# A change to a kernel

A Trainium2 kernel in raw Bass. Each change is traced through the code before it is run; then its result is given, and at the end why.

## The inputs

From the reference program:

~~~python
kernel_name = 'mk_decoder_preln_d1_seqx_r4_6d44ad'
~~~

The reference program's inputs, by name, type and shape:

~~~text
x: float32 [8, 512, 512]
ctx_1024: float32 [8, 64, 256]
mask_BxS2_bf1: bool [8, 64]
L0_attn_Wq: float32 [16, 512, 32]
L0_attn_bq: float32 [16, 32]
L0_attn_Wk: float32 [16, 512, 32]
L0_attn_bk: float32 [16, 32]
L0_attn_Wv: float32 [16, 512, 32]
L0_attn_bv: float32 [16, 32]
L0_attn_Wo: float32 [512, 512]
L0_attn_bo: float32 [512]
L0_xattn_Wq: float32 [512, 2048]
L0_xattn_Wk: float32 [256, 1024]
L0_xattn_Wv: float32 [256, 1024]
L0_xattn_Wo: float32 [2048, 512]
L0_ffn_A: float32 [8, 64, 512]
L0_ffn_Bw: float32 [8, 512, 64]
L0_ffn_Wg: float32 [8, 512]
~~~

## The kernel

This version passes the check below. Parts that the changes do not touch are left out, as marked.

~~~python
import concourse.bass as bass
from concourse import mybir
from concourse.alu_op_type import AluOpType as ALU
from contextlib import ExitStack
F32 = mybir.dt.float32
F32R = mybir.dt.float32r
F16 = mybir.dt.float16
BF16 = mybir.dt.bfloat16
U8 = mybir.dt.uint8
ACT = mybir.ActivationFunctionType
AX = mybir.AxisListType.X
P = 128
B, T, D = 8, 512, 512
TT = T // P
KT = D // P
H, HD = 16, D // 16
QUADS = H * HD // P
HQ = H // QUADS
XH, XG, XD = 16, 8, 128
S = 64
DC = 256
CT = DC // P
E, R = 8, 64
# ... lines 24 to 26 left out
def raw(ap):
    return ap.bitcast(F32)
def product(nc, out, lhs, rhs, start, stop):
    pairs = [(lhs[0], rhs[0]), (lhs[0], rhs[1]), (lhs[1], rhs[0])]
    for n, (a, b) in enumerate(pairs):
        last = nc.tensor.matmul(out, a, b, start=start and n == 0, stop=stop and n == 2)
    return last
def wait_all(engine, *waits):
    values = [v if isinstance(v, int) else engine.snap(v) for _, v in waits]
    for (sem, _), v in zip(waits, values):
        engine.wait_ge(sem, v)
def cross_products(nc, w_group, ctx_t, m_dram, vw_dram, w_self, self_split):
# ... lines 39 to 42 left out
    USES, BANKS = 2 + HH * KT + BP * HH, 6
    assert USES % BANKS == 0
    BS = B * S
    with ExitStack() as ctx:
        def sb(name, shape, dt):
            return ctx.enter_context(nc.sbuf_tensor("c_" + name, shape, dt))
        def sem(name):
            return ctx.enter_context(nc.semaphore("c_" + name))
# ... lines 51 to 53 left out
        w_hi, w_lo = (sb(f"w_{n}", [P, 2, COLS], F32R) for n in ("hi", "lo"))
# ... lines 55 to 59 left out
        bank = [ctx.enter_context(nc.psum_tensor(f"c_bank{n}", [P, 512], F32)) for n in range(BANKS)]
# ... lines 61 to 151 left out
        def _(dve):
            dve.wait_ge(ctx_hi_ready, 1)
            nc.vector.tensor_tensor(c_lo[:, :, :], c_raw[:, :, :], raw(c_hi[:, :, :]), ALU.subtract).then_inc(ctx_lo_ready, 1)
            def group(n, par):
                for kv in range(2):
                    dve.wait_ge(kv_hi_ready, n * 2 + kv + 1)
                    nc.vector.scalar_tensor_tensor(kv_lo[:, par, kv, :], bank[kv][:, :], XD ** -0.5 if kv == 0 else 1.0,
                                                   raw(kv_hi[:, par, kv, :]), ALU.mult, ALU.subtract)\
                        .then_inc(kv_lo_ready, 1)
                dve.wait_ge(m_stored, n * 16 + 16)
                for u in range(3, 2 + HH * KT, 2):
                    h, t = divmod(u - 2, KT)
                    dve.wait_ge(bank_full, n * USES + u + 1)
                    nc.vector.tensor_copy(m_out[:, :, t, h, :], bank[u % BANKS][:, :].rearrange("p (b s) -> p b s", b=B))\
                        .then_inc(m_by_dve, 1)
                dve.wait_ge(vw_stored, n * 64 + 64)
                for u in range(3 + HH * KT, USES, 2):
                    bp, h = divmod(u - 2 - HH * KT, HH)
                    dve.wait_ge(bank_full, n * USES + u + 1)
                    nc.vector.tensor_copy(vw_out[:, bp, h, :], bank[u % BANKS][:, :]).then_inc(vw_by_dve, 1)
            def split_self(k):
                dve.wait_ge(ws_hi_ready, 2 * k + 2)
                nc.vector.scalar_tensor_tensor(ws_lo[:, k, 0:D], ws_raw[:, k, 0:D], HD ** -0.5, raw(ws_hi[:, k, 0:D]),
                                               ALU.mult, ALU.subtract).then_inc(ws_lo_ready, 1)
                nc.vector.tensor_tensor(ws_lo[:, k, D:], ws_raw[:, k, D:], raw(ws_hi[:, k, D:]), ALU.subtract).then_inc(ws_lo_ready, 1)
            with dve.Fori(0, XG // 2 - 1) as i:
# ... lines 178 to 186 left out
        def _(pe):
            pe.wait_ge(ctx_lo_ready, 1)
            def group(n, par, first):
                pe.wait_ge(w_lo_ready, n + 1)
                def drained(u):
                    before, m = (u - BANKS, n) if u >= BANKS else (u - BANKS + USES, n - 1)
                    if u < BANKS and first:
                        return
                    if before < 2:
                        pe.wait_ge(kv_lo_ready, m * 2 + before + 1)
                    elif before < 2 + HH * KT:
                        pe.wait_ge((m_by_act, m_by_dve)[before % 2], m * 4 + (before - 2) // 2 + 1)
                    else:
                        pe.wait_ge((vw_by_act, vw_by_dve)[before % 2], m * 4 + (before - 2 - HH * KT) // 2 + 1)
                for kv, kind in enumerate("kv"):
                    drained(kv)
                    for t in range(CT):
                        last = product(nc, bank[kv][:, :], [wslice(w, par, kind)[:, t, :] for w in (w_hi, w_lo)],
                                       [c[:, t, :] for c in (c_hi, c_lo)], t == 0, t == CT - 1)
                    last.then_inc(bank_full, 1)
                pe.wait_ge(kv_lo_ready, n * 2 + 1)
                for u in range(2, 2 + HH * KT):
                    h, t = divmod(u - 2, KT)
                    drained(u)
                    product(nc, bank[u % BANKS][:, :], [wslice(w, par, "q")[:, h, t * P:(t + 1) * P] for w in (w_hi, w_lo)],
                            [k[:, par, 0, :] for k in (kv_hi, kv_lo)], True, True).then_inc(bank_full, 1)
                pe.wait_ge(kv_lo_ready, n * 2 + 2)
                for u in range(2 + HH * KT, USES):
                    bp, h = divmod(u - 2 - HH * KT, HH)
                    drained(u)
                    product(nc, bank[u % BANKS][:, :], [v[:, par, 1, bp * P:(bp + 1) * P] for v in (kv_hi, kv_lo)],
                            [wslice(w, par, "o")[:, h, :] for w in (w_hi, w_lo)], True, True).then_inc(bank_full, 1)
            group(0, 0, True)
            group(1, 1, False)
            with pe.Fori(1, XG // 2) as i:
                group(i * 2, 0, False)
                group(i * 2 + 1, 1, False)
def units_of_batch():
    out = []
    for q in range(QUADS):
        for i in range(TT):
            step = max(1, TT // (i + 1)) if i < 2 else 1
            step = min(step, HQ)
# ... lines 230 to 260 stand in the diff
    ENDS = [q * TT + i if heads[-1] == HQ - 1 else None for q, i, heads in UNITS]
    with ExitStack() as ctx:
        def sb(name, shape, dt):
            return ctx.enter_context(nc.sbuf_tensor("a_" + name, shape, dt))
        def pb(name):
            return ctx.enter_context(nc.psum_tensor("a_" + name, [P, 512], F32))
        def sem(name):
            return ctx.enter_context(nc.semaphore("a_" + name))
        w_hi, w_lo = self_split
        bias = sb("bias", [P, 3, QUADS], F32)
        bias_q = sb("bias_q", [P, QUADS], F32)
        bo_all = sb("bo_all", [P, D], F32)
        ident = sb("ident", [P, P], F32)
# ... lines 274 to 277 left out
        x_in = sb("x_in", [P, TT, D], F32)
        x_res = sb("x_res", [P, TT, D], F32)
        stats = sb("stats", [P, TT, 6], F32)
        moments = sb("moments", [P, TT, 2], F32)
        beat = sb("beat", [P, TT], F32)
        var_eps = sb("var_eps", [P, TT], F32)
        rstd = sb("rstd", [P, TT], F32)
# ... lines 285 to 291 stand in the diff
        v = sb("v", [P, TT, H, 3, HD], BF16)
        neg_max = sb("neg_max", [P, GROUPS * HQ], F32)
        sums = sb("sums", [P, GROUPS * HQ], F32)
        probs = sb("probs", [P, 2, T], F32)
        pt_hi, pt_lo = (sb(f"pt_{n}", [P, 2, T], F16) for n in ("hi", "lo"))
        y_sum = sb("y_sum", [P, 2, P], F32)
        y_rec = sb("y_rec", [P, 2, HQ], F32)
        y = sb("y", [P, TT, D], F32)
        gemm = [pb(f"gemm{n}") for n in range(2)]
        score = [pb(f"score{n}") for n in range(2)]
# ... lines 302 to 308 stand in the diff
        qk_hi_ready = sem("qk_hi_ready")
        stacked = [sem(f"stacked{n}") for n in range(2)]
        v1_ready, v2_ready, v_ready = sem("v1_ready"), sem("v2_ready"), sem("v_ready")
        score_full, max_ready, probs_ready = sem("score_full"), sem("max_ready"), sem("probs_ready")
        turned_full, pt_hi_ready, pt_ready = sem("turned_full"), sem("pt_hi_ready"), sem("pt_ready")
        y_full, y_summed, y_ready = sem("y_full"), sem("y_summed"), sem("y_ready")
        yt_hi_ready = sem("yt_hi_ready")
# ... lines 316 to 371 stand in the diff
            nc.gpsimd.memset(ident[:, :], 0.0).then_inc(consts_pool, 1)
            nc.gpsimd.memset(causal[:, :], 0.0).then_inc(consts_pool, 1)
            nc.gpsimd.memset(minus_half[:, :], -0.5).then_inc(consts_pool, 1)
            pool.wait_ge(consts_pool, 3)
            nc.gpsimd.affine_select(out=ident[:, :], in_=ident[:, :], compare_op=ALU.not_equal, fill=1.0,
                                    base=0, pattern=[[-1, P]], channel_multiplier=1).then_inc(consts_pool, 1)
            nc.gpsimd.affine_select(out=causal[:, :], in_=causal[:, :], compare_op=ALU.is_ge, fill=MASKED,
                                    base=0, pattern=[[-1, P]], channel_multiplier=1).then_inc(consts_pool, 1)
            pool.wait_ge(small_loaded, 32)
# ... lines 381 to 417 stand in the diff
                elif kind == "yt":
# ... lines 419 to 477 stand in the diff
            dve.wait_ge(consts_pool, 5)
            nc.vector.tensor_copy(ident_bf[:, :], ident[:, :]).then_inc(consts_ready, 1)
            nc.vector.tensor_copy(causal_bf[:, :], causal[:, :]).then_inc(consts_ready, 1)
            dve.wait_ge(small_loaded, 32)
            nc.vector.tensor_scalar(bias_q[:, :], bias[:, 0, :], HD ** -0.5, None, ALU.mult).then_inc(consts_ready, 1)
            dve.wait_ge(consts_ready, 3)
            def ln_stats(b, t):
                dve.wait_ge(x_loaded, b * 16 + 16)
                nc.vector.bn_stats(stats[:, t, :], x_in[:, t, :]).then_inc(stats_ready, 1)
            def ln_moments(b, t):
                dve.wait_ge(stats_ready, b * TT + t + 1)
                nc.vector.memset(beat[:, t:t + 1], 0.0).then_inc(moments_ready, 1)
                nc.vector.bn_aggr(moments[:, t, :], stats[:, t, :]).then_inc(moments_ready, 1)
            def ln_variance(b):
                dve.wait_ge(moments_ready, 2 * (b * TT + TT))
                nc.vector.tensor_scalar(var_eps[:, :], moments[:, :, 1], EPS, None, ALU.add).then_inc(var_ready, 1)
            def ln_normalise(b, t):
# ... lines 495 to 505 stand in the diff
                    ins = nc.vector.scalar_tensor_tensor(yt_lo[:, n, :], bank[:, :], bias[:, 2, n:n + 1], raw(yt_hi[:, n, :]),
# ... lines 507 to 523 stand in the diff
            def row_max(b, n):
                q, i, heads = UNITS[n]
                width, k = (i + 1) * P, len(heads)
                c = (q * TT + i) * HQ + heads[0]
# ... lines 528 to 583 stand in the diff
                ln_moments(0, t)
# ... lines 585 to 628 stand in the diff
                    pe.wait_ge(stacked[q % 2], (b * 2 + q // 2 + 1) * STACK_DMAS)
                width = (i + 1) * P
                st = stack[q % 2]
                for k, j in enumerate(heads):
                    at = k * width
                    nc.tensor.matmul(score[n % 2][:, at:at + width], st[:, 0, j, i * P:(i + 1) * P], st[:, 1, j, 0:width],
                                     start=True, stop=False)
# ... lines 636 to 697 stand in the diff
    PAIRS = HS // P
    MW = XG * KT * 2 * S
    assert MW == XG * D
    def neighbour(b, t, d):
        bb, tt = b + (t + d) // TT, (t + d) % TT
        if isinstance(b, int) and not 0 <= bb < B:
            return None
        return bb, tt, bb * TT + tt
    with ExitStack() as ctx:
        def sb(name, shape, dt):
            return ctx.enter_context(nc.sbuf_tensor("b_" + name, shape, dt))
        def pb(name, shape=(P, 512)):
            return ctx.enter_context(nc.psum_tensor("b_" + name, list(shape), F32))
        def sem(name):
            return ctx.enter_context(nc.semaphore("b_" + name))
# ... lines 713 to 719 left out
        ident = sb("ident", [P, P], F32)
# ... lines 721 to 723 left out
        mask_u8 = sb("mask_u8", [P, B * S], U8)
        mask_f = sb("mask_f", [P, B * S], F32)
        mask_add = sb("mask_add", [P, B, S], BF16)
        any_key = sb("any_key", [P, B], F32)
# ... lines 728 to 734 left out
        row_max = sb("row_max", [P, XH], F32)
# ... lines 736 to 738 left out
        probs = sb("probs", [P, XH, S], F32)
        pt_hi, pt_lo = (sb(f"pt_{n}", [P, PAIRS, P], F32R) for n in ("hi", "lo"))
# ... lines 741 to 751 left out
        turn = [pb(f"turn{n}") for n in range(2)]
        score = pb("score", (P, 2, 512))
# ... lines 754 to 759 left out
        MC = MW // M_CHUNKS
# ... lines 761 to 767 left out
        xn_ready = {k: sem(f"xn{k}_ready") for k in (2, 3)}
# ... lines 769 to 771 left out
        pt_full, pt_hi_ready, pt_ready = sem("pt_full"), sem("pt_hi_ready"), sem("pt_ready")
        score_full, max_ready, shifted, exp_ready = sem("score_full"), sem("max_ready"), sem("shifted"), sem("exp_ready")
        sum_ready, inv_ready, scale_ready, probs_ready = sem("sum_ready"), sem("inv_ready"), sem("scale_ready"), sem("probs_ready")
# ... lines 775 to 780 left out
        def run(engine, step, before=None):
# ... lines 782 to 1149 left out
    x1_dram = nc.dram_tensor("x1_dram", [B, T, D], F32, kind="Internal").ap()
# ... lines 1151 to 1162 left out
    heads = [np.asarray(w).transpose(1, 0, 2).reshape(D, H * HD) for w in (L0_attn_Wq, L0_attn_Wk, L0_attn_Wv)]
# ... lines 1164 to 1183 left out
~~~

## The check

Each version is built for the chip and then run in the instruction-level simulator with its race detector on. The run must end, and the outputs must be finite and agree with the reference within bounds. A version can fail by a data race, a semaphore race, a deadlock, NaN or inf, wrong values, a read of memory that it has not written, or a refusal by the build. The simulator fills memory that was never written with NaN and refuses most reads of bytes that still belong to an earlier tile.

## Change 1, to the kernel above

~~~diff
--- before.py
+++ after.py
@@ -230,31 +230,27 @@
             for j in range(0, HQ, step):
                 out.append((q, i, list(range(j, j + step))))
     return out
-def products_beside(more):
-    def at(quad, m):
-        return quad * NU // QUADS + m
-    NU = len(units_of_batch())
-    steps = [[] for _ in range(NU)]
-    def qk(quad, part, first):
-        for k in range(KT):
-            steps[first + k].append(("qk", 2 * quad + part, k))
-    for quad in range(2):
-        qk(quad + 2, 0, at(quad, 0))
-        qk(quad + 2, 1, at(quad, KT))
-    if more:
-        for k in range(KT):
-            steps[at(2, k)].append(("xt", k, None))
-        qk(0, 0, at(2, KT))
-        qk(0, 1, at(2, 2 * KT))
-        qk(1, 0, at(3, 1))
-        qk(1, 1, at(3, KT + 2))
-    steps[at(3, KT + 1)].append(("yt", 0, None))
-    steps[at(3, 10)].append(("yt", 1, None))
-    return steps
+STEPS = {"xt": 1, "yt": 1, "qk": KT, "v": 2 * KT, "o": KT}
+def beside_units(uses):
+    units = len(units_of_batch()) // 2
+    passes = {"xt": 4, "yt": 4, "qk": 3, "v": 1.5, "o": 3}
+    steps = [(kind, n, k) for kind, n in uses for k in range(STEPS[kind])]
+    out, done, total = [[] for _ in range(units)], 0, sum(passes[kind] for kind, _, _ in steps)
+    unit, completed = 0, -1
+    for kind, n, k in steps:
+        unit = max(unit, int(done / total * (units - 1)))
+        if k == STEPS[kind] - 1:
+            unit = max(unit, completed + 1)
+            completed = unit
+        out[unit].append((kind, n, k))
+        done += passes[kind]
+    assert not out[-1]
+    return out
 def self_attention(nc, x, self_split, bias_self, bo, x1_dram):
     UNITS = units_of_batch()
     NU = len(UNITS)
     PQ = NU // QUADS
+    HU = NU // 2
     GROUPS = QUADS * TT
     V3 = 3 * HD
     WQ, WK, WV, WO = (n * D for n in range(4))
@@ -285,7 +281,7 @@
         xn = sb("xn", [P, TT, D], F32)
         xt_hi, xt_lo = (sb(f"xt_{n}", [P, KT, T], F32R) for n in ("hi", "lo"))
         yt_hi, yt_lo = (sb(f"yt_{n}", [P, QUADS, T], F32R) for n in ("hi", "lo"))
-        qk = sb("qk", [P, 4, T], F32R)
+        qk = [sb(f"qk{n}", [P, 4, T], F32R) for n in range(2)]
         Q_LO, Q_HI, K_HI, K_LO = range(4)
         stack = [sb(f"stack{n}", [3 * HD, 2, HQ, T], F32R) for n in range(2)]
         v_rest = sb("v_rest", [P, 2, D], F32)
@@ -302,7 +298,7 @@
         turned = [pb(f"turned{n}") for n in range(2)]
         out_y = [pb(f"out_y{n}") for n in range(2)]
         small_loaded, consts_pool, consts_ready = sem("small_loaded"), sem("consts_pool"), sem("consts_ready")
-        x_loaded, x_res_ready = sem("x_loaded"), sem("x_res_ready")
+        x_loaded, x_res_loaded, x_res_ready = sem("x_loaded"), sem("x_res_loaded"), sem("x_res_ready")
         var_ready, rstd_ready, xn_ready = sem("var_ready"), sem("rstd_ready"), sem("xn_ready")
         gemm_full, gemm_drained = sem("gemm_full"), sem("gemm_drained")
         xt_hi_ready = sem("xt_hi_ready")
@@ -316,56 +312,93 @@
         x1_stored = sem("x1_stored")
         stats_ready, moments_ready = sem("stats_ready"), sem("moments_ready")
         block = ctx.enter_context(nc.Block())
-        BESIDE = {more: products_beside(more) for more in (True, False)}
-        FIRST_USES = [("xt", k) for k in range(KT)] + [("qk", 0), ("qk", 1)] + [("v", t) for t in range(TT)] + [("qk", 2), ("qk", 3)]
-        USES = {more: [(kind, n) for steps in BESIDE[more] for kind, n, k in steps if k in (None, KT - 1)]
-                + [("yt", 2)] + ([("v", t) for t in range(TT)] if more else []) + [("yt", 3)] + [("o", t) for t in range(TT)]
-                for more in (True, False)}
-        G_ALL = len(USES[True])
-        assert G_ALL % 2 == 0 and len(FIRST_USES) % 2 == 0
-        def use_of(b, more, kind, n):
-            if b is None:
-                u = FIRST_USES.index((kind, n))
-                return u, gemm[u % 2]
-            u = USES[more].index((kind, n))
-            return b * G_ALL + len(FIRST_USES) + u, gemm[u % 2]
+        LATE = ([("xt", k) for k in range(KT)] + [("yt", 0), ("yt", 1), ("qk", 0), ("qk", 1), ("v", 0), ("v", 1),
+                                                  ("yt", 2), ("qk", 2), ("qk", 3)])
+        EARLY = [("v", 2), ("v", 3), ("yt", 3), ("qk", 4), ("qk", 5)] + [("o", t) for t in range(TT)] + [("qk", 6), ("qk", 7)]
+        AHEAD = [("xt", k) for k in range(KT)] + [("qk", 0), ("qk", 1), ("v", 0), ("v", 1), ("qk", 2), ("qk", 3)]
+        late, early = beside_units(LATE), beside_units(EARLY)
+        def only(steps, wanted):
+            return [[step for step in unit if wanted(step[0])] for unit in steps]
+        BESIDE = {"first": only(early, lambda kind: kind not in ("yt", "o")), "late": late, "early": early,
+                  "last": only(late, lambda kind: kind == "yt")}
+        def completed(steps):
+            return [(kind, n) for unit in steps for kind, n, k in unit if k == STEPS[kind] - 1]
+        USES = {"first": AHEAD + completed(BESIDE["first"]), "loop": completed(late) + completed(early),
+                "last": completed(BESIDE["last"]) + [("yt", 3)] + [("o", t) for t in range(TT)]}
+        FIRST, G_ALL = len(USES["first"]), len(USES["loop"])
+        assert G_ALL % 2 == 0 and FIRST % 2 == 0
+        for steps in (late, early):
+            ends = [m for m, unit in enumerate(steps) for kind, n, k in unit if kind == "qk" and n % 2 and k == KT - 1]
+            assert all(m + 1 + 2 >= (j + 1) * PQ - 1 for j, m in enumerate(ends))
+        def use_of(it, kind, n):
+            table = "first" if it is None else "last" if isinstance(it, int) and it == B - 1 else "loop"
+            u = USES[table].index((kind, n))
+            return (u if it is None else it * G_ALL + FIRST + u), gemm[u % 2]
         def drained(use):
             return use + 3
+        def values(u, part):
+            half, pair = divmod(u, 2)
+            return v[:, pair * 2:pair * 2 + 2, half * H // 2:(half + 1) * H // 2, part, :]
+        def rest(u):
+            return v_rest[:, u % 2, :].rearrange("p (t h d) -> p t h d", t=2, d=HD)
+        def next_batch(it):
+            return 0 if it is None else it + 1
+        def unit_at(b, n):
+            d = -1 if n < 0 else n // NU
+            if isinstance(b, int) and not 0 <= b + d < B:
+                return None
+            return b + d, n - d * NU
+        def halves(engine, half):
+            half(0, 0, None, BESIDE["first"], True)
+            with engine.Fori(0, B - 2) as b:
+                half(b, HU, b, BESIDE["late"], True)
+                half(b + 1, 0, b, BESIDE["early"], True)
+            half(B - 2, HU, B - 2, BESIDE["late"], False)
+            half(B - 1, 0, B - 2, BESIDE["early"], False)
+            half(B - 1, HU, B - 1, BESIDE["last"], False)
         STACK_DMAS = 16 * 3 * HQ
         @block.sync
         def _(sp):
             def load_x(b):
                 sp.dma_start(x_in[:, :, :], x[bass.ds(b, 1)].rearrange("b (t p) c -> p (b t) c", p=P)).then_inc(x_loaded, 16)
-            def stack_quad(b, q, it, more):
-                sp.wait_ge(gemm_drained, drained(use_of(it, more, "qk", 2 * q + 1)[0]))
+            def stack_quad(b, q, it):
+                sp.wait_ge(gemm_drained, drained(use_of(it, "qk", 2 * q + 1)[0]))
                 st = stack[q % 2]
                 for j in range(HQ):
                     rows = slice(j * HD, (j + 1) * HD)
                     for r, (of_q, of_k) in enumerate([(Q_HI, K_HI), (Q_HI, K_LO), (Q_LO, K_HI)]):
                         sp.dma_start(raw(st[r * HD:(r + 1) * HD, :, j, :]),
-                                     raw(qk[rows, of_q:of_k + 1:of_k - of_q, :])).then_inc(stacked[q % 2], 16)
-            def batch(b, more):
-                if more:
-                    wait_all(sp, (xn_ready, (b + 1) * TT), (x_res_ready, b + 1))
-                    load_x(b + 1)
-                for q in range(2, QUADS):
-                    stack_quad(b, q, b, more)
-                if more:
-                    for q in range(2):
-                        stack_quad(b + 1, q, b, more)
+                                     raw(qk[q % 2][rows, of_q:of_k + 1:of_k - of_q, :])).then_inc(stacked[q % 2], 16)
+            def store_x1(it):
                 for t in range(TT):
-                    sp.wait_ge(gemm_drained, drained(use_of(b, more, "o", t)[0]))
-                    sp.dma_start(x1_dram[bass.ds(b, 1), t * P:(t + 1) * P, :].rearrange("b p c -> p (b c)"),
+                    sp.wait_ge(gemm_drained, drained(use_of(it, "o", t)[0]))
+                    sp.dma_start(x1_dram[bass.ds(it, 1), t * P:(t + 1) * P, :].rearrange("b p c -> p (b c)"),
                                  x_res[:, t, :]).then_inc(x1_stored, 16)
+            def half(b, n0, it, beside, more):
+                if n0:
+                    if more:
+                        sp.wait_ge(xn_ready, (b + 2) * TT)
+                        load_x(b + 2)
+                    sp.wait_ge(x1_stored, b * TT * 16 + 16)
+                    sp.dma_start(x_res[:, :, :], x[bass.ds(b, 1)].rearrange("b (t p) c -> p (b t) c", p=P)).then_inc(x_res_loaded, 16)
+                    if not (isinstance(b, int) and b == B - 1):
+                        stack_quad(b + 1, 0, it)
+                        stack_quad(b + 1, 1, it)
+                else:
+                    stack_quad(b, 2, it)
+                    if it is not None:
+                        store_x1(it)
+                    stack_quad(b, 3, it)
             load_x(0)
             sp.dma_start(bias[:, :, :], bias_self).then_inc(small_loaded, 16)
             sp.dma_start(bo_all[:, :], bo.to_broadcast([P, D])).then_inc(small_loaded, 16)
             sp.sem_inc(x1_stored, 16)
-            for q in range(2):
-                stack_quad(0, q, None, True)
-            with sp.Fori(0, B - 1) as b:
-                batch(b, True)
-            batch(B - 1, False)
+            sp.wait_ge(xn_ready, TT)
+            load_x(1)
+            stack_quad(0, 0, None)
+            stack_quad(0, 1, None)
+            halves(sp, half)
+            store_x1(B - 1)
             sp.wait_ge(x1_stored, B * TT * 16 + 16)
         @block.gpsimd
         def _(pool):
@@ -381,37 +414,38 @@
             def reciprocal_deviation(b):
                 pool.wait_ge(var_ready, b + 1)
                 nc.gpsimd.tensor_tensor(rstd[:, :], var_eps[:, :], minus_half[:, :], ALU.pow).then_inc(rstd_ready, 1)
-            def values_third(b):
-                for t in range(TT):
-                    pool.wait_ge(v2_ready, b * TT + t + 1)
-                    nc.gpsimd.tensor_tensor(v[:, t, :, 2, :], v_rest[:, t % 2, :].rearrange("p (h d) -> p h d", h=H),
-                                            v[:, t, :, 1, :], ALU.subtract).then_inc(v_ready, 1)
-            def batch(b, more):
-                pool.wait_ge(x1_stored, b * TT * 16 + 16)
-                pool.wait_ge(x_loaded, b * 16 + 16)
-                nc.gpsimd.tensor_tensor(x_res[:, :, :], x_in[:, :, :], bo_all[:, :].unsqueeze(1).to_broadcast([P, TT, D]),
-                                        ALU.add).then_inc(x_res_ready, 1)
-                for g in range(GROUPS):
+            def values_third(b, u):
+                pool.wait_ge(v2_ready, b * 4 + u + 1)
+                nc.gpsimd.tensor_tensor(values(u, 2), rest(u), values(u, 1), ALU.subtract).then_inc(v_ready, 1)
+            def half(b, n0, it, beside, more):
+                g0 = GROUPS // 2 if n0 else 0
+                for g in range(g0, g0 + GROUPS // 2):
                     q, i = divmod(g, TT)
-                    if g == TT + 2 and more:
-                        reciprocal_deviation(b + 1)
                     pool.wait_ge(y_summed, b * GROUPS + g + 1)
                     nc.gpsimd.tensor_tensor(y[:, i, q * P:(q + 1) * P].rearrange("p (h d) -> p h d", h=HQ),
                                             y_sum[:, g % 2, :].rearrange("p (h d) -> p h d", h=HQ),
                                             y_rec[:, g % 2, :].unsqueeze(2).to_broadcast([P, HQ, HD]),
                                             ALU.mult).then_inc(y_ready, 1)
-                if more:
-                    values_third(b + 1)
+                    if g == 1:
+                        values_third(b, 2)
+                        values_third(b, 3)
+                    if g == 2 and more:
+                        reciprocal_deviation(b + 1)
+                    if g == 2 * TT + 2:
+                        pool.wait_ge(x_res_loaded, b * 16 + 16)
+                        nc.gpsimd.tensor_tensor(x_res[:, :, :], x_res[:, :, :], bo_all[:, :].unsqueeze(1).to_broadcast([P, TT, D]),
+                                                ALU.add).then_inc(x_res_ready, 1)
+                    if g in (3 * TT + 1, 3 * TT + 2) and not (isinstance(b, int) and b == B - 1):
+                        values_third(b + 1, g - 3 * TT - 1)
             reciprocal_deviation(0)
-            values_third(0)
-            with pool.Fori(0, B - 1) as b:
-                batch(b, True)
-            batch(B - 1, False)
+            values_third(0, 0)
+            values_third(0, 1)
+            halves(pool, half)
         @block.scalar
         def _(act):
             act.wait_ge(consts_ready, 3)
-            def high_part(it, more, kind, n):
-                use, bank = use_of(it, more, kind, n)
+            def high_part(it, kind, n):
+                use, bank = use_of(it, kind, n)
                 act.wait_ge(gemm_full, use + 1)
                 if kind == "xt":
                     nc.scalar.activation(xt_hi[:, n, :], bank[:, :], ACT.Copy).then_inc(xt_hi_ready, 1)
@@ -419,59 +453,49 @@
                     nc.scalar.activation(yt_hi[:, n, :], bank[:, :], ACT.Identity, bias=bias[:, 2, n:n + 1]).then_inc(yt_hi_ready, 1)
                 elif kind == "qk":
                     q, part = divmod(n, 2)
-                    b = 0 if it is None else it + 1 if q < 2 else it
-                    if part == 0 and not (it is None and q == 0):
-                        before = b * 2 + (q - 1) // 2
-                        act.wait_ge(stacked[(q - 1) % 2], (before + 1) * STACK_DMAS)
-                    nc.scalar.activation(qk[:, (Q_HI, K_HI)[part], :], bank[:, :], ACT.Identity,
+                    b = next_batch(it)
+                    if part == 0 and not (it is None and q < 2):
+                        act.wait_ge(stacked[q % 2], (b * 2 + q // 2) * STACK_DMAS)
+                    nc.scalar.activation(qk[q % 2][:, (Q_HI, K_HI)[part], :], bank[:, :], ACT.Identity,
                                          bias=bias_q[:, q:q + 1] if part == 0 else bias[:, 1, q:q + 1]).then_inc(qk_hi_ready, 1)
-                else:
-                    nc.scalar.activation(v[:, n, :, 0, :], bank[:, :].rearrange("p (h d) -> p h d", h=H), ACT.Copy).then_inc(v1_ready, 1)
-            def values(it):
-                for t in range(TT + 1):
-                    if t < TT:
-                        high_part(it, True, "v", t)
-                    if t:
-                        act.wait_ge(gemm_drained, drained(use_of(it, True, "v", t - 1)[0]))
-                        nc.scalar.activation(v[:, t - 1, :, 1, :], v_rest[:, (t - 1) % 2, :].rearrange("p (h d) -> p h d", h=H),
-                                             ACT.Copy).then_inc(v2_ready, 1)
-            def batch(b, more):
-                def exps(n):
-                    q, i, heads = UNITS[n]
-                    width = (i + 1) * P
-                    act.wait_ge(max_ready, b * NU + n + 1)
-                    for k, j in enumerate(heads):
-                        c = (q * TT + i) * HQ + j
-                        ins = nc.scalar.activation(probs[:, n % 2, k * width:(k + 1) * width],
-                                                   score[n % 2][:, k * width:(k + 1) * width], ACT.Exp,
-                                                   bias=neg_max[:, c:c + 1], accum_out=sums[:, c:c + 1])
-                    ins.then_inc(probs_ready, 1)
-                def probs_hi(n):
-                    q, i, heads = UNITS[n]
-                    width = (i + 1) * P * len(heads)
-                    act.wait_ge(turned_full, b * NU + n + 1)
-                    nc.scalar.activation(pt_hi[:, n % 2, 0:width], turned[n % 2][:, 0:width], ACT.Copy).then_inc(pt_hi_ready, 1)
-                for n in range(NU):
-                    exps(n)
-                    if n:
-                        probs_hi(n - 1)
-                        for kind, m, k in BESIDE[more][n - 1]:
-                            if k in (None, KT - 1):
-                                high_part(b, more, kind, m)
-                probs_hi(NU - 1)
-                high_part(b, more, "yt", 1)
-                high_part(b, more, "yt", 2)
-                if more:
-                    values(b)
-                high_part(b, more, "yt", 3)
-            for kind, n in FIRST_USES:
-                if kind != "v":
-                    high_part(None, True, kind, n)
-                elif n == 0:
-                    values(None)
-            with act.Fori(0, B - 1) as b:
-                batch(b, True)
-            batch(B - 1, False)
+                elif kind == "v":
+                    nc.scalar.activation(values(n, 0), bank[:, :].rearrange("p (t h d) -> p t h d", t=2, d=HD),
+                                         ACT.Copy).then_inc(v1_ready, 1)
+            def values_second(it, n):
+                act.wait_ge(gemm_drained, drained(use_of(it, "v", n)[0]))
+                nc.scalar.activation(values(n, 1), rest(n), ACT.Copy).then_inc(v2_ready, 1)
+            def exps(b, n):
+                q, i, heads = UNITS[n]
+                width = (i + 1) * P
+                act.wait_ge(max_ready, b * NU + n + 1)
+                for k, j in enumerate(heads):
+                    c = (q * TT + i) * HQ + j
+                    ins = nc.scalar.activation(probs[:, n % 2, k * width:(k + 1) * width],
+                                               score[n % 2][:, k * width:(k + 1) * width], ACT.Exp,
+                                               bias=neg_max[:, c:c + 1], accum_out=sums[:, c:c + 1])
+                ins.then_inc(probs_ready, 1)
+            def probs_hi(b, n):
+                q, i, heads = UNITS[n]
+                width = (i + 1) * P * len(heads)
+                act.wait_ge(turned_full, b * NU + n + 1)
+                nc.scalar.activation(pt_hi[:, n % 2, 0:width], turned[n % 2][:, 0:width], ACT.Copy).then_inc(pt_hi_ready, 1)
+            def half(b, n0, it, beside, more):
+                for m in range(HU):
+                    exps(b, n0 + m)
+                    if unit_at(b, n0 + m - 1):
+                        probs_hi(*unit_at(b, n0 + m - 1))
+                    for kind, n in completed(beside[max(0, m - 1):m]):
+                        high_part(it, kind, n)
+                    for kind, n in completed(beside[max(0, m - 2):max(0, m - 1)]):
+                        if kind == "v":
+                            values_second(it, n)
+            for kind, n in AHEAD:
+                high_part(None, kind, n)
+                if kind == "v":
+                    values_second(None, n)
+            halves(act, half)
+            probs_hi(B - 1, NU - 1)
+            high_part(B - 1, "yt", 3)
         @block.vector
         def _(dve):
             dve.sem_inc(gemm_drained, 2)
@@ -495,11 +519,11 @@
                 dve.wait_ge(rstd_ready, b + 1)
                 nc.vector.tensor_scalar(xn[:, t, :], x_in[:, t, :], moments[:, t, 0:1], rstd[:, t:t + 1],
                                         ALU.subtract, ALU.mult).then_inc(xn_ready, 1)
-            def low_part(it, more, kind, n):
-                use, bank = use_of(it, more, kind, n)
-                ahead = 0 if it is None else it + 1
+            def low_part(it, kind, n):
+                use, bank = use_of(it, kind, n)
+                b = next_batch(it)
                 if kind == "xt":
-                    dve.wait_ge(xt_hi_ready, ahead * KT + n + 1)
+                    dve.wait_ge(xt_hi_ready, b * KT + n + 1)
                     ins = nc.vector.tensor_tensor(xt_lo[:, n, :], bank[:, :], raw(xt_hi[:, n, :]), ALU.subtract)
                 elif kind == "yt":
                     dve.wait_ge(yt_hi_ready, it * QUADS + n + 1)
@@ -507,17 +531,19 @@
                                                          ALU.add, ALU.subtract)
                 elif kind == "qk":
                     q, part = divmod(n, 2)
-                    dve.wait_ge(qk_hi_ready, ((ahead if q < 2 else it) * QUADS + q) * 2 + part + 1)
-                    ins = nc.vector.scalar_tensor_tensor(qk[:, (Q_LO, K_LO)[part], :], bank[:, :],
+                    dve.wait_ge(qk_hi_ready, (b * QUADS + q) * 2 + part + 1)
+                    ins = nc.vector.scalar_tensor_tensor(qk[q % 2][:, (Q_LO, K_LO)[part], :], bank[:, :],
                                                          bias_q[:, q:q + 1] if part == 0 else bias[:, 1, q:q + 1],
-                                                         raw(qk[:, (Q_HI, K_HI)[part], :]), ALU.add, ALU.subtract)
+                                                         raw(qk[q % 2][:, (Q_HI, K_HI)[part], :]), ALU.add, ALU.subtract)
                 elif kind == "v":
-                    dve.wait_ge(v1_ready, ahead * TT + n + 1)
-                    if n >= 2:
-                        dve.wait_ge(v_ready, ahead * TT + n - 1)
-                    ins = nc.vector.tensor_tensor(v_rest[:, n % 2, :].rearrange("p (h d) -> p h d", h=H),
-                                                  bank[:, :].rearrange("p (h d) -> p h d", h=H), v[:, n, :, 0, :], ALU.subtract)
+                    dve.wait_ge(v1_ready, b * 4 + n + 1)
+                    if not (it is None and n < 2):
+                        dve.wait_ge(v_ready, b * 4 + n - 1)
+                    ins = nc.vector.tensor_tensor(rest(n), bank[:, :].rearrange("p (t h d) -> p t h d", t=2, d=HD),
+                                                  values(n, 0), ALU.subtract)
                 else:
+                    if n == 0:
+                        dve.wait_ge(x_res_ready, it + 1)
                     dve.wait_ge(gemm_full, use + 1)
                     ins = nc.vector.tensor_tensor(x_res[:, n, :], bank[:, :], x_res[:, n, :], ALU.add)
                 ins.then_inc(gemm_drained, 1)
@@ -528,56 +554,41 @@
                 dve.wait_ge(score_full, b * NU + n + 1)
                 nc.vector.tensor_reduce(neg_max[:, c:c + k], score[n % 2][:, 0:k * width].rearrange("p (h s) -> p h s", h=k),
                                         AX, ALU.max, negate=True).then_inc(max_ready, 1)
-            def batch(b, more):
-                def probs_lo(n):
-                    q, i, heads = UNITS[n]
-                    width = (i + 1) * P * len(heads)
-                    dve.wait_ge(pt_hi_ready, b * NU + n + 1)
-                    nc.vector.tensor_tensor(pt_lo[:, n % 2, 0:width], turned[n % 2][:, 0:width], pt_hi[:, n % 2, 0:width],
-                                            ALU.subtract).then_inc(pt_ready, 1)
-                def outputs(g):
-                    dve.wait_ge(y_full, b * GROUPS + g + 1)
-                    if g >= 2:
-                        dve.wait_ge(y_ready, b * GROUPS + g - 1)
-                    nc.vector.reciprocal(y_rec[:, g % 2, :], sums[:, g * HQ:(g + 1) * HQ])
-                    nc.vector.tensor_reduce(y_sum[:, g % 2, :].rearrange("p (h d) -> p h d", h=HQ),
-                                            out_y[g % 2][:, 0:HQ * V3].rearrange("p (h k d) -> p h d k", h=HQ, k=3),
-                                            AX, ALU.add).then_inc(y_summed, 1)
-                for n in range(NU):
-                    q, m = divmod(n, PQ)
-                    if n + 2 < NU:
-                        row_max(b, n + 2)
-                    if n >= 2 and ENDS[n - 2] is not None:
-                        outputs(ENDS[n - 2])
-                    probs_lo(n)
-                    for kind, u, k in BESIDE[more][n - 1] if n else []:
-                        if k in (None, KT - 1):
-                            low_part(b, more, kind, u)
-                    if more and q == 1:
-                        if m < TT:
-                            ln_stats(b + 1, m)
-                        if 0 < m <= TT:
-                            ln_moments(b + 1, m - 1)
-                        if m == TT + 1:
+            def probs_lo(b, n):
+                q, i, heads = UNITS[n]
+                width = (i + 1) * P * len(heads)
+                dve.wait_ge(pt_hi_ready, b * NU + n + 1)
+                nc.vector.tensor_tensor(pt_lo[:, n % 2, 0:width], turned[n % 2][:, 0:width], pt_hi[:, n % 2, 0:width],
+                                        ALU.subtract).then_inc(pt_ready, 1)
+            def outputs(b, n):
+                g = ENDS[n]
+                if g is None:
+                    return
+                dve.wait_ge(y_full, b * GROUPS + g + 1)
+                if not (isinstance(b, int) and b == 0 and g < 2):
+                    dve.wait_ge(y_ready, b * GROUPS + g - 1)
+                nc.vector.reciprocal(y_rec[:, g % 2, :], sums[:, g * HQ:(g + 1) * HQ])
+                nc.vector.tensor_reduce(y_sum[:, g % 2, :].rearrange("p (h d) -> p h d", h=HQ),
+                                        out_y[g % 2][:, 0:HQ * V3].rearrange("p (h k d) -> p h d k", h=HQ, k=3),
+                                        AX, ALU.add).then_inc(y_summed, 1)
+            def half(b, n0, it, beside, more):
+                for m in range(HU):
+                    if unit_at(b, n0 + m + 2):
+                        row_max(*unit_at(b, n0 + m + 2))
+                    if unit_at(b, n0 + m - 2):
+                        outputs(*unit_at(b, n0 + m - 2))
+                    probs_lo(b, n0 + m)
+                    for kind, n in completed(beside[max(0, m - 1):m]):
+                        low_part(it, kind, n)
+                    if n0 == 0 and more:
+                        if TT <= m < 2 * TT:
+                            ln_stats(b + 1, m - TT)
+                        if TT < m <= 2 * TT:
+                            ln_moments(b + 1, m - 1 - TT)
+                        if m == 2 * TT + 1:
                             ln_variance(b + 1)
-                        if m >= PQ - TT:
-                            ln_normalise(b + 1, m - (PQ - TT))
-                low_part(b, more, "yt", 1)
-                for n in (NU - 2, NU - 1):
-                    if n == NU - 1:
-                        low_part(b, more, "yt", 2)
-                    if ENDS[n] is not None:
-                        outputs(ENDS[n])
-                if more:
-                    for t in range(TT):
-                        low_part(b, more, "v", t)
-                low_part(b, more, "yt", 3)
-                if more:
-                    row_max(b + 1, 0)
-                    row_max(b + 1, 1)
-                dve.wait_ge(x_res_ready, b + 1)
-                for t in range(TT):
-                    low_part(b, more, "o", t)
+                        if m >= HU - TT:
+                            ln_normalise(b + 1, m - (HU - TT))
             for t in range(TT):
                 ln_stats(0, t)
             for t in range(TT):
@@ -585,44 +596,54 @@
             ln_variance(0)
             for t in range(TT):
                 ln_normalise(0, t)
-            for kind, n in FIRST_USES:
-                low_part(None, True, kind, n)
+            for use in AHEAD:
+                low_part(None, *use)
             row_max(0, 0)
             row_max(0, 1)
-            with dve.Fori(0, B - 1) as b:
-                batch(b, True)
-            batch(B - 1, False)
+            halves(dve, half)
+            for n in (NU - 2, NU - 1):
+                outputs(B - 1, n)
+            low_part(B - 1, "yt", 3)
+            for t in range(TT):
+                low_part(B - 1, "o", t)
         @block.tensor
         def _(pe):
             pe.wait_ge(consts_ready, 3)
-            def step_of_product(it, more, kind, n, k):
-                use, out = use_of(it, more, kind, n)
-                b = 0 if it is None else it
-                if k in (None, 0):
-                    if kind == "xt" and it is not None:
-                        pe.wait_ge(xn_ready, (it + 2) * TT)
+            def step_of_product(it, kind, n, k):
+                use, out = use_of(it, kind, n)
+                if k == 0:
+                    if kind == "xt":
+                        pe.wait_ge(xn_ready, (next_batch(it) + 1) * TT)
                     if kind == "yt":
-                        pe.wait_ge(y_ready, b * GROUPS + (n + 1) * TT)
-                    pe.wait_ge(gemm_drained, drained(use - 2))
+                        pe.wait_ge(y_ready, it * GROUPS + (n + 1) * TT)
+                    if (kind, n) == ("o", 0):
+                        pe.wait_ge(gemm_drained, drained(use_of(it, "yt", QUADS - 1)[0]))
+                    else:
+                        pe.wait_ge(gemm_drained, drained(use - 2))
                 if kind in ("xt", "yt"):
                     for t in range(TT):
                         last = nc.tensor.transpose(out[:, t * P:(t + 1) * P], (xn if kind == "xt" else y)[:, t, n * P:(n + 1) * P],
                                                    ident[:, :])
                 elif kind == "qk":
                     if n == 0:
-                        pe.wait_ge(gemm_drained, drained(use_of(it, more, "xt", k)[0]))
+                        pe.wait_ge(gemm_drained, drained(use_of(it, "xt", k)[0]))
                     col = (WQ, WK)[n % 2] + n // 2 * P
                     last = product(nc, out[:, :], [w[:, k, col:col + P] for w in (w_hi, w_lo)],
                                    [xt[:, k, :] for xt in (xt_hi, xt_lo)], k == 0, k == KT - 1)
+                elif kind == "v":
+                    half, pair = divmod(n, 2)
+                    t, k4 = divmod(k, KT)
+                    col, tok = WV + half * D // 2, (pair * 2 + t) * P
+                    last = product(nc, out[:, t * D // 2:(t + 1) * D // 2], [xt[:, k4, tok:tok + P] for xt in (xt_hi, xt_lo)],
+                                   [w[:, k4, col:col + D // 2] for w in (w_hi, w_lo)], k4 == 0, k4 == KT - 1)
                 else:
-                    col, tokens = (WV, (xt_hi, xt_lo)) if kind == "v" else (WO, (yt_hi, yt_lo))
-                    last = product(nc, out[:, :], [xt[:, k, n * P:(n + 1) * P] for xt in tokens],
-                                   [w[:, k, col:col + D] for w in (w_hi, w_lo)], k == 0, k == KT - 1)
-                if k in (None, KT - 1):
+                    last = product(nc, out[:, :], [yt[:, k, n * P:(n + 1) * P] for yt in (yt_hi, yt_lo)],
+                                   [w[:, k, WO:WO + D] for w in (w_hi, w_lo)], k == 0, k == KT - 1)
+                if k == STEPS[kind] - 1:
                     last.then_inc(gemm_full, 1)
-            def whole_product(it, more, kind, n):
-                for k in [None] if kind in ("xt", "yt") else range(KT):
-                    step_of_product(it, more, kind, n, k)
+            def whole_product(it, kind, n):
+                for k in range(STEPS[kind]):
+                    step_of_product(it, kind, n, k)
             def scores(b, n):
                 q, i, heads = UNITS[n]
                 if n % PQ == 0:
@@ -636,62 +657,51 @@
                     last = nc.tensor.matmul(score[n % 2][:, at + i * P:at + width], ident_bf[:, :], causal_bf[:, :],
                                             start=False, stop=True)
                 last.then_inc(score_full, 1)
-            def batch(b, more):
-                def turn(n):
-                    q, i, heads = UNITS[n]
-                    pe.wait_ge(probs_ready, b * NU + n + 1)
-                    for c in range((i + 1) * len(heads)):
-                        last = nc.tensor.transpose(turned[n % 2][:, c * P:(c + 1) * P], probs[:, n % 2, c * P:(c + 1) * P],
-                                                   ident[:, :])
-                    last.then_inc(turned_full, 1)
-                def weigh(n):
-                    q, i, heads = UNITS[n]
-                    g = q * TT + i
-                    pe.wait_ge(pt_ready, b * NU + n + 1)
-                    if heads[0] == 0:
-                        if g >= 2:
-                            pe.wait_ge(y_summed, b * GROUPS + g - 1)
-                        if q == 0:
-                            pe.wait_ge(v_ready, b * TT + i + 1)
-                    for k, j in enumerate(heads):
-                        at = j * V3
-                        for s in range(i + 1):
-                            c = (k * (i + 1) + s) * P
-                            val = v[:, s, q * HQ + j, :, :].rearrange("p k d -> p (k d)")
-                            nc.tensor.matmul(out_y[g % 2][:, at:at + V3], pt_hi[:, n % 2, c:c + P], val,
-                                             start=s == 0, stop=False)
-                            last = nc.tensor.matmul(out_y[g % 2][:, at:at + 2 * HD], pt_lo[:, n % 2, c:c + P], val[:, 0:2 * HD],
-                                                    start=False, stop=s == i)
-                    if ENDS[n] is not None:
-                        last.then_inc(y_full, 1)
-                for n in range(NU):
-                    turn(n)
-                    if n + 2 < NU:
-                        scores(b, n + 2)
-                    for step in BESIDE[more][n]:
-                        step_of_product(b, more, *step)
-                    if n:
-                        weigh(n - 1)
-                whole_product(b, more, "yt", 2)
-                weigh(NU - 1)
-                if more:
-                    for t in range(TT):
-                        whole_product(b, more, "v", t)
-                whole_product(b, more, "yt", 3)
-                if more:
-                    scores(b + 1, 0)
-                    scores(b + 1, 1)
-                pe.wait_ge(gemm_drained, drained(use_of(b, more, "yt", 3)[0]))
-                for t in range(TT):
-                    whole_product(b, more, "o", t)
-            pe.wait_ge(xn_ready, TT)
-            for use in FIRST_USES:
-                whole_product(None, True, *use)
+            def turn(b, n):
+                q, i, heads = UNITS[n]
+                pe.wait_ge(probs_ready, b * NU + n + 1)
+                for c in range((i + 1) * len(heads)):
+                    last = nc.tensor.transpose(turned[n % 2][:, c * P:(c + 1) * P], probs[:, n % 2, c * P:(c + 1) * P],
+                                               ident[:, :])
+                last.then_inc(turned_full, 1)
+            def weigh(b, n):
+                q, i, heads = UNITS[n]
+                g = q * TT + i
+                pe.wait_ge(pt_ready, b * NU + n + 1)
+                if heads[0] == 0:
+                    if not (isinstance(b, int) and b == 0 and g < 2):
+                        pe.wait_ge(y_summed, b * GROUPS + g - 1)
+                    if q % 2 == 0 and i % 2 == 0:
+                        pe.wait_ge(v_ready, b * 4 + q + i // 2 + 1)
+                for k, j in enumerate(heads):
+                    at = j * V3
+                    for s in range(i + 1):
+                        c = (k * (i + 1) + s) * P
+                        val = v[:, s, q * HQ + j, :, :].rearrange("p k d -> p (k d)")
+                        nc.tensor.matmul(out_y[g % 2][:, at:at + V3], pt_hi[:, n % 2, c:c + P], val,
+                                         start=s == 0, stop=False)
+                        last = nc.tensor.matmul(out_y[g % 2][:, at:at + 2 * HD], pt_lo[:, n % 2, c:c + P], val[:, 0:2 * HD],
+                                                start=False, stop=s == i)
+                if ENDS[n] is not None:
+                    last.then_inc(y_full, 1)
+            def half(b, n0, it, beside, more):
+                for m in range(HU):
+                    turn(b, n0 + m)
+                    if unit_at(b, n0 + m + 2):
+                        scores(*unit_at(b, n0 + m + 2))
+                    for step in beside[m]:
+                        step_of_product(it, *step)
+                    if unit_at(b, n0 + m - 1):
+                        weigh(*unit_at(b, n0 + m - 1))
+            for use in AHEAD:
+                whole_product(None, *use)
             scores(0, 0)
             scores(0, 1)
-            with pe.Fori(0, B - 1) as b:
-                batch(b, True)
-            batch(B - 1, False)
+            halves(pe, half)
+            weigh(B - 1, NU - 1)
+            whole_product(B - 1, "yt", 3)
+            for t in range(TT):
+                whole_product(B - 1, "o", t)
 def cross_attention_and_experts(nc, x1_dram, m_dram, vw_dram, mask, w_experts, w_gate, out):
     HS = XH * S
     HALF = XG // 2
~~~

### Trace

1. Hunks in order.
   - `products_beside` becomes `STEPS`/`beside_units`, and `HU = NU // 2` is added.
   - `qk` becomes two SBUF buffers, and semaphore `x_res_loaded` is new.
   - The `LATE`/`EARLY`/`AHEAD` tables, `use_of`, `drained`, `values`, `rest`, `unit_at` and `halves` are new.
   - SP: `stack_quad`, `store_x1`, `load_x` two batches ahead, `x_res` loaded by DMA.
   - Pool: `x_res` biased in place, `values_third` per use.
   - ACT: `high_part`, `values_second`, and half loops.
   - DVE: `low_part`, `outputs`, and LN moved to the early half.
   - PE: `step_of_product` has changed waits, v is in two 256-column pieces, and there are half loops.

2. Tables. A quad has 1+2+4+4 = 11 units, so NU=44, PQ=11, HU=22.
   - LATE total is 16+12+48+24 = 100. Completing units are xt 0-3, yt0 4, yt1 5, qk0 6, qk1 9, v0 12, v1 14, yt2 15, qk2 17, qk3 20.
   - EARLY total is 124. Completing units are v2 1, v3 3, yt3 4, qk4 6, qk5 8, o0 10, o1 12, o2 14, o3 16, qk6 18, qk7 20.
   - `out[-1]` is empty in both. The qk ends 9,20 and 8,20 satisfy the assert (12≥10, 23≥21, 11≥10).
   - FIRST = 10+6 = 16 and G_ALL = 13+11 = 24, both even. The build-time asserts hold.

3. Space. In bytes:
   - w 65536, bo 2048, ident/causal group about 1552
   - x_in/x_res/xn 24576, xt+yt 32768, qk 16384, stacks 32768
   - v_rest 4096, v 12288, probs 4096, pt 4096, y_sum 1024, y 8192, small tensors about 784

   The sum is about 210208, below the about 208 KiB that the default DMA scratch leaves. Lines 274 to 277 are left out and their sizes are inferred. It fits.

4. Is `stack[q%2]` overwritten while scores still read it? `stack_quad` waits for qk(2q+1) to drain. For qk1 at late unit 9, PE has already issued scores(33), and the old quad ends at 32. For qk5 at early unit 8, scores(10) precedes it, and quad 0 ends at 10. The two ends at 20 cover relative unit 21. In each case the scores stand before the product in PE order, and matmuls complete in order.

5. `qk[q%2]`: ACT waits `stacked[q % 2] >= (b*2 + q//2)*STACK_DMAS`. For q=2, b=0 that is one set, which is quad 0. For q=0, b=1 it is two sets, which are quads 0 and 2. Each buffer's last DMA read is covered. The skipped `it is None and q < 2` uses are first writes.

6. v. `values(u, part)` has shape [P,2,8,32], three free dims, as does `rest(u)`. v0/v1 replace heads 0-7 after weigh(21) at late m=0. v2 completes at early m=1, after weigh(b,43) at m=0, and ACT waits `gemm_full`. The waits `b*4+q+i//2+1` give 1,2,3,4 for a batch. `v_rest` slot reuse waits `b*4+n-1`, which is the third part of use n-2. The two PSUM groups of 256 columns run one after the other, so the second `first_mm` clears bits of finished sums only. This is sound.

7. x_in and x_res. `load_x(b+2)` waits `xn_ready` (b+2)*4, and Pool no longer reads `x_in`. The x_res load waits `x1_stored` b*64+16, Pool waits `x_res_loaded` b*16+16, and DVE waits `x_res_ready` it+1 at o0. The chain closes.

8. Deadlock candidates.
   - Pool after g=13 needs `v2_ready` of v0, from ACT at m=14. DVE's low part for it is at m=13 and needs an old `v_ready` only.
   - Pool after g=1 needs v3's second part, from ACT at m=5. DVE's next dependent output is at m=8.
   - Pool after g=2 needs `ln_variance` at DVE m=9. `outputs(3)` is at m=12.
   - yt3 at early m=4 needs y group 15, whose output is DVE m=1.

   No cycle appears.

9. gemm bank reuse on PE. The general guard is `gemm_drained >= drained(use - 2)`, i.e. use+1: two initial increments plus all uses through use-2. The exception is `if (kind, n) == ("o", 0): pe.wait_ge(gemm_drained, drained(use_of(it, "yt", QUADS - 1)[0]))`, and it replaces the guard. In the "last" table yt3 stands directly before o0, so its wait is the stronger one. In the loop table the order is v2 13, v3 14, yt3 15, qk4 16, qk5 17, o0 18. With it=0, o0 is use 34 on `gemm[0]`, which last held qk4 (use 32, also `gemm[0]`). The wait is drained(31)=34, while qk4 drained means 35. So this wait does not cover DVE's read of the bank. Is it ordered otherwise?

10. Other chains.
    - o0 k=0 has done=52, and 52/124*21=8.8, so it lies in `beside[8]`. qk4 ended in `beside[6]`.
    - DVE's `low_part(it,"qk",4)` is at DVE m=7, after `row_max(9)` and `probs_lo(7)`.
    - PE before o0 at m=8: `turn(8)` waits probs_ready through unit 8. ACT's exps(8) needs max_ready of unit 8, which is DVE's row_max at m=6.
    - scores(10) waits on nothing, since 10 is not a multiple of 11.
    - The last pt_ready wait is weigh(6) at m=7, which is DVE probs_lo(6) at m=6. weigh(7) stands after `beside[8]`.
    - qk5's k=0 waited only for use 31.

    ACT's read of qk4 (ACT m=7) precedes exps(8) and is covered. DVE's read at m=7 is behind every event PE has observed, so nothing orders the scalar_tensor_tensor reading `gemm[0]` against o0's first matmul writing it.

11. Does the first matmul touch the same bytes? It does: `out[:, :]` with start on, the whole bank. By the Trainium skill's PSUM page a TensorE write beside a VectorE read of one bank and quadrant is a collision, and a late read would take wrong K_LO or Q_LO values. Here the value would be Q_LO of quad 2.

12. Remaining places. The `sums` and `neg_max` columns are rewritten only after DVE's own later steps. y quad reuse follows y_full, behind the yt transposes. The final stores wait on their o drains. No fault appears in them.

13. Weighing. One missing order stands out: o0 in the early half starts on the bank of qk4 with a wait one short, in each of the seven loop iterations. Timing may often hide it, since DVE is usually near m=7 when PE reaches m=8, but a detector that follows semaphores should report it before any value differs. The forecast is a data race on the gemm PSUM bank.

Verdict before the run: it fails with a data race (chance of passing: 9 in 100).

### Result

The version failed with a data race.

~~~text
PsumBankConflict: PSUM bank conflict (core 0): PE WRITE(a_gemm0) and the earlier DVE READ(a_gemm0) both use PSUM bank 0, partitions 0-31, and nothing orders them: the earlier instruction is DVE instruction #308 and engine PE is only synchronized with DVE instructions through #302.
Prior Instruction I-2905 : DVE TensorScalarPtr wait:S[a_qk_hi_ready]>=R[DVE_tmp_2902] out=[dt.float32r@a_qk0_set:[[2048, 128], [1, 512]]] in=[dt.float32@a_gemm0_set:[[512, 128], [1, 512]], dt.float32@a_bias_q_set+2:[[4, 128], [1, 1]], dt.float32@a_qk0_set+512:[[2048, 128], [1, 512]]] op0=AluOpType.add reverse0=False op1=AluOpType.subtract reverse1=False apply_transpose=False is_tensor_scalar_addr=False is_scalar_tensor_tensor=True is_tensor_tensor_scan=False negate_second_output=False  update:S[a_gemm_drained]++1
Current Instruction I-4998 :  PE Matmult wait:S[a_gemm_drained]>=R[PE_tmp_4950] out=[dt.float32@a_gemm0_set:[[512, 128], [1, 512]]] in=[dt.float32r@w_self_hi_set+1536:[[8192, 128], [1, 512]], dt.float32r@a_yt_hi_set:[[2048, 128], [1, 128]]] start_tensor_calc=True stop_tensor_calc=False tile_size=(128, 128) tile_position=(0, 0) 
~~~

## Trying a fix

Steps 9 and 10 found it. DVE #308 (I-2905), reading a_gemm0 with a_bias_q_set+2 into qk0's Q_LO slot, is qk4's low part; I-4998, reading w_self_hi from 1536, is o0's first matmul. PE is synchronized only through #302, so o0 also needs the ordinary bank guard.

~~~diff
--- before.py
+++ after.py
@@ -617,8 +617,7 @@
                     if kind == "yt":
                         pe.wait_ge(y_ready, it * GROUPS + (n + 1) * TT)
+                    pe.wait_ge(gemm_drained, drained(use - 2))
                     if (kind, n) == ("o", 0):
                         pe.wait_ge(gemm_drained, drained(use_of(it, "yt", QUADS - 1)[0]))
-                    else:
-                        pe.wait_ge(gemm_drained, drained(use - 2))
                 if kind in ("xt", "yt"):
                     for t in range(TT):
~~~

In the loop o0 now waits for 35 at it=0, which includes qk4's drain; in the last table the retained wait still covers yt3. DVE reaches qk4 at m=7 without needing o0 or weigh(7), so no wait cycle appears. No memory is added. The main remaining risk is another missing order that this early stop hid, since the change is large. Chance of passing: 86 in 100.

The patched version passed the check.

The run confirms that the pair is ordered in the simulator and that the check finds no second fault behind it; the patched version was not run on a chip. The patch cures the fault and takes back one branch of the change only. What it gives up is the unsafe overlap of o0's first matmul with DVE's read; in each table one of o0's two waits is redundant. No other use in the printed `step_of_product` skips the guard.

## Why change 1 failed

The rule that decides is the Trainium skill's PSUM page: a TensorE write and a VectorE read of one bank and quadrant must be ordered. Before change 1, `pe.wait_ge(gemm_drained, drained(use - 2))` was unconditional, and the yt3 wait stood apart ahead of the o products. The change moved the guard into an `else`.

A chip is exposed too when the accesses overlap. That page gives `PSUM_COLLISION` and mostly wrong data for the reader.

The trace in hindsight. Steps 9 and 10 decided it. Counting DVE instructions from `probs_lo(6)` as #302 makes the qk4 low part #308, as the message has it.

Step 13 is false in "each of the seven loop iterations". `Fori(0, B - 2)` makes six trips, and the seventh early half is the peeled `half(B - 1, 0, B - 2, ...)`.

Step 8 is false in "DVE's next dependent output is at m=8". `outputs` there has g=2 and waits only for the g=0 product, which Pool issues before that block. The first output that depends on it is g=4, at m=13. The no-cycle finding stands, and the patched version's pass settles it for the simulator.

Step 1 is false in calling `drained` and `use_of` new: `drained` stands unchanged in the diff, and `use_of` is rewritten.

Step 3 rested on left-out lines; the version did build.

To carry over. When a special-case wait replaces a general bank-reuse guard, compute both values in every use table. By itself the special wait suffices only where its use is at least as late as the bank's previous occupant, as in "last" but not in "loop". Elsewhere each access of the occupant by another engine must be ordered before the write in some other way, as the `probs_ready` wait in `turn` does here for ACT's read but not for DVE's.
